# A change to a kernel

A Trainium2 kernel in raw Bass for eight cores. Each change is traced through the code before it is run; then its result is given, and at the end why.

## The inputs

From the reference program:

~~~python
kernel_name = 'mk_prb_d1_jaxref_2048_b0e0e7'
def setup_inputs(seed: int = 0):
    np.random.seed(seed)
    _w = jnp.asarray
    def _L0_attn_setup():
        import jax, jax.numpy as jnp
        import numpy as np
        key = jax.random.key(seed)
        k1, k2, k3, k4 = jax.random.split(key, 4)
        B, S, E, A = (4, 4096, 2048, 2048)
        scale = 1.0 / np.sqrt(E)
        return {'embedded': jax.random.normal(k1, (B, S, E), dtype=jnp.float32), 'Wk': jax.random.normal(k2, (A, E), dtype=jnp.float32) * scale, 'Wq': jax.random.normal(k3, (A, E), dtype=jnp.float32) * scale, 'Wv': jax.random.normal(k4, (A, E), dtype=jnp.float32) * scale}
    _L0_attn_in = _L0_attn_setup()
    def _L0_ffn_setup():
        import jax, jax.numpy as jnp
        import numpy as np
        LHS_BITS = 8
        RHS_BITS = 8
        def fake_quant(x, bits, axes):
            qmax = 2.0 ** (bits - 1) - 1.0
            amax = jnp.max(jnp.abs(x), axis=axes, keepdims=True)
            scale = jnp.where(amax > 0, amax / qmax, jnp.ones_like(amax))
            q = jnp.clip(jnp.round(x / scale), -qmax, qmax) * scale
            return x + jax.lax.stop_gradient(q - x)
        key = jax.random.key(seed)
        k1, k2, k3 = jax.random.split(key, 3)
        B, S, D, F = (4, 2048, 2048, 2048)
        x = jax.random.normal(k1, (B, S, D), dtype=jnp.float32)
        kernel = jax.random.normal(k2, (D, F), dtype=jnp.float32) * (1.0 / np.sqrt(D))
        bias = jax.random.normal(k3, (F,), dtype=jnp.float32) * 0.02
        return {'x': x, 'kernel': kernel, 'bias': bias}
    _L0_ffn_in = _L0_ffn_setup()
    _d = {
        "L0_attn_embedded": _L0_attn_in["embedded"],
        "L0_attn_Wk": _L0_attn_in["Wk"],
        "L0_attn_Wq": _L0_attn_in["Wq"],
        "L0_attn_Wv": _L0_attn_in["Wv"],
        "L0_ffn_kernel": _L0_ffn_in["kernel"],
        "L0_ffn_bias": _L0_ffn_in["bias"],
    }
    _x0 = _d["L0_attn_embedded"]
    _d["L0_attn_embedded"] = jax.random.normal(jax.random.fold_in(jax.random.key(seed), 1), (4, 4096, 2048), dtype=_x0.dtype)
    del _x0
    return _d
~~~

## The kernel

This version passes the check below. Parts that the changes do not touch are left out, as marked.

~~~python
import math
import numpy as np
from contextlib import ExitStack
import concourse.bass as bass
import concourse.mybir as mybir
from concourse.bass_utils import run_bass_kernel_spmd
F32 = mybir.dt.float32
BF16 = mybir.dt.bfloat16
AF = mybir.ActivationFunctionType
ALU = mybir.AluOpType
AX = mybir.AxisListType
S = 4096
E = 2048
NCH = E // 128
NT = S // 256
# ... lines 16 to 22 left out
POOL_W = CONST_W + 204 * KB
ORDER = [("D", 0), ("D", 1), ("F", 0), ("H", 0), ("F", 1), ("D", 2), ("H", 1), ("F", 2), ("D", 3), ("H", 2),
# ... lines 25 to 33 stand in the diff
    def __init__(self, pool_h, ps_h):
        self.f = pool_h.ap()
# ... lines 36 to 39 left out
        self.base = {"X": CONST_W, "Q": CONST_W + 64 * KB, "R": CONST_W + 128 * KB}
    def const(self, n):
        o = self.off
        self.off = o + (n + 3) // 4 * 4
        assert self.off <= CONST_W
        return self.f[:, o:o + n]
    def f32(self, region, kb, n):
        o = self.base[region] + kb * KB
        return self.f[:, o:o + n]
    def bf16(self, region, kb, n):
        o = 2 * (self.base[region] + kb * KB)
        return self.b[:, o:o + n]
    def bank(self, b, n=512):
        return self.ps[:, 512 * b:512 * b + n]
    def bankb(self, b, n=1024):
        return self.psb[:, 1024 * b:1024 * b + n]
def buffers(m):
    v = Names()
    v.identf = m.const(128)
    o = m.off
    m.const(64)
    v.identb = m.b[:, 2 * o:2 * o + 128]
    v.srow = m.const(NT)
    v.sy = m.const(NT)
    v.st6 = [m.const(24), m.const(24)]
    v.mv = [m.const(2), m.const(2)]
    v.small = [m.const(8), m.const(8)]
    v.ysmall = [m.const(4), m.const(4)]
# ... lines 68 to 84 stand in the diff
    v.nxb = m.bf16("R", 64, E)
# ... lines 86 to 94 stand in the diff
    v.y = [m.f32("R", 40 + 8 * k, E) for k in range(2)]
    v.nyb = [m.bf16("R", 56 + 4 * k, E) for k in range(2)]
    v.xo = [m.f32("X", 32 + 8 * k, E) for k in range(2)]
    v.xob = [m.bf16("X", 48 + 4 * k, E) for k in range(2)]
    v.xoT = m.bf16("X", 56, 2 * E)
    v.ring = [m.bf16("X", 16 * k, 4 * E) for k in range(4)]
    v.qo = [m.bf16("R", 16, 4 * E), m.bf16("R", 0, 4 * E)]
    v.xf = [m.f32("R", 32 + 8 * k, E) for k in range(4)]
    v.ny = [m.bf16("R", 64 + 4 * k, E) for k in range(2)]
    v.masks = m.f32("R", 72, 768)
    v.s = m.f32("Q", 0, 64 * KB).rearrange("p (b j k) -> p b j k", j=4, k=512)
    v.sb = m.bf16("Q", 0, 128 * KB).rearrange("p (b j k) -> p b j k", j=4, k=1024)
    v.tmp = [m.f32("Q", 56 + 2 * k, 512) for k in range(2)]
    return v
def semaphores(sem):
# ... lines 110 to 124 stand in the diff
    s.ring = [sem("ring%d_loaded" % k) for k in range(4)]
    s.ringw = [sem("ring%d_wv_loaded" % k) for k in range(4)]
    s.qp = [sem("qp%d_loaded" % k) for k in range(2)]
    s.xf = [sem("xin%d_loaded" % k) for k in range(4)]
    s.ny = [sem("nyin%d_loaded" % k) for k in range(2)]
    s.st = [sem("stage%d_stored" % k) for k in range(3)]
    s.xns = [sem("xn%d_stored" % k) for k in range(2)]
    s.nxs = sem("nxT_stored")
    s.xto = sem("xnT_own_stored")
# ... lines 134 to 137 left out
    s.pA = sem("pe_m_jobs")
    s.pB = sem("pe_q_jobs")
# ... lines 140 to 142 left out
    s.pF = sem("pe_pv_items")
    s.pH = sem("pe_out_jobs")
    s.ptr = sem("pe_transposed")
    s.pmx = sem("pe_max_transposed")
# ... lines 147 to 153 stand in the diff
    s.aon = sem("act_other_normalised")
    s.any = sem("act_ny_cast")
# ... lines 156 to 158 left out
    s.dch = sem("dve_chain")
    s.dbn = sem("dve_stats")
    s.dmv = sem("dve_variance")
    s.dxn = sem("dve_xn")
    s.dt = sem("dve_nx_scaled")
# ... lines 164 to 170 stand in the diff
    s.don = sem("dve_other_stats")
    s.dS = sem("dve_scores_copied")
    s.dneg = sem("dve_negmax")
# ... lines 174 to 179 stand in the diff
    return [(b, j) for b in range(2 * G + 2) for j in range(4) if b <= 2 * G or j >= 2]
def score_jobs_before(G):
# ... lines 182 to 196 left out
    n = sum(len(exps(g, i)) for g in range(G) for i in range(4))
    return n + sum(len(exps(G, i)) for i in range(j + 1))
# ... lines 199 to 204 stand in the diff
    items = []
    released = [None] * 4
    uses = {}
    def add(stage, G, part, done):
        r = len(items)
        z = (0, 1, 2, 0, 1, 3)[r] if r < 6 else (2, 0, 1, 3)[(r - 6) % 4]
        loaded = (s.ringw if stage == "H" else s.ring)[z]
        uses[(stage == "H", z)] = uses.get((stage == "H", z), 0) + 1
        items.append((stage, G, part, z, loaded, 32 * uses[(stage == "H", z)], released[z]))
        released[z] = done
    for stage, G in ORDER:
        if stage == "D":
            jobs = score_jobs(G)
            for b in range(2 * G + 2):
# ... lines 219 to 226 stand in the diff
    return items
def p_places(stage, G):
    if (stage, G) not in P_PLACES:
# ... lines 230 to 239 left out
    for stage, G in ORDER:
# ... lines 241 to 250 left out
def build_nc():
    nc = bass.Bass("TRN2", target_bir_lowering=False)
    d = Names()
    d.xo = nc.dram_tensor("xo", [NT, 128, E], F32, kind="ExternalInput").ap()
    d.xx = nc.dram_tensor("xx", [NT, 128, E], F32, kind="ExternalInput").ap()
    d.wq0 = nc.dram_tensor("wq0", [128, 16, 1024], F32, kind="ExternalInput").ap()
# ... lines 257 to 274 stand in the diff
        m = Mem(pool_h, ps_h)
        u = buffers(m)
        s = semaphores(lambda name: es.enter_context(nc.semaphore(name)))
# ... lines 278 to 293 left out
            def _(e):
                vector_program(e, m, u, s)
# ... lines 296 to 303 stand in the diff
    if released:
        q.wait_ge(released[0], released[1])
    if stage == "D":
        d3 = chunk3(dst, 512)
        q.dma_start(out=d3[:, :, 0:256], in_=d.xnTo[part]).then_inc(loaded, 16)
        q.dma_start(out=d3[:, :, 256:512], in_=d.xnTx[part]).then_inc(loaded, 16)
# ... lines 310 to 322 stand in the diff
        q.wait_ge(s.xto, 64 * (G + 1))
# ... lines 324 to 350 stand in the diff
    for n in range(4):
        load_nx(n)
    q.wait_ge(s.pB, 64)
# ... lines 354 to 364 left out
    q.wait_ge(s.aon, NT)
# ... lines 366 to 368 left out
    for r in range(3, len(items)):
        stage, G, part = items[r][0:3]
        if r == 5:
            q.wait_ge(s.xtx, 128)
            for k in range(2):
                q.wait_ge(s.xns[k], 256)
        if stage == "D" and part == 0 and G >= 2:
# ... lines 376 to 379 left out
    for j in range(4):
        q.wait_ge(s.dout, 60 + j + 1)
# ... lines 382 to 426 stand in the diff
    g.wait_ge(s.pB, 64)
    load_other(0)
    load_other(1)
    for n in range(NT):
# ... lines 431 to 437 left out
    def rows(t, z):
        return t[4 * (z // 4):4 * (z // 4) + 4, :, 512 * (z % 4):512 * (z % 4) + 512].rearrange("j p k -> p j k")
    def load_xf(t):
        g.dma_start(out=chunk3(u.xf[t % 4], 512), in_=rows(d.xo, t)).then_inc(s.xf[t % 4], 16)
    def load_ny(t):
        g.dma_start(out=chunk3(u.ny[t % 2], 512), in_=rows(d.nyS, t)).then_inc(s.ny[t % 2], 16)
    g.wait_ge(s.any, NT)
# ... lines 445 to 449 left out
    g.wait_ge(s.gadd, 4 * NT)
# ... lines 451 to 453 left out
    for t in range(15):
# ... lines 455 to 458 left out
        g.dma_start(out=rows(d.out, t), in_=chunk3(u.xf[t % 4], 512)).then_inc(s.out[t % 4], 16)
# ... lines 460 to 466 left out
def tensor_program(t, m, u, s):
    copied = [None] * 8
    def bank_free(b):
        if copied[b]:
            t.wait_ge(copied[b][0], copied[b][1])
    def transpose_tile(src, k):
        for h in range(2):
            bank_free(6 + h)
            for c in range(8):
                p = t.transpose(m.bankb(6 + h)[:, 128 * c:128 * c + 128],
# ... lines 477 to 515 stand in the diff
        if e == 0:
# ... lines 517 to 543 stand in the diff
        if f == 0:
            t.wait_ge(s.nxl[n % 4], 16 * (n // 4 + 1))
        for c in range(NCH):
            p = t.matmul(m.bank(b), u.nxl[n % 4][:, 128 * c:128 * c + 128],
                         u.nk[:, E * c + 512 * f:E * c + 512 * f + 512], start=c == 0, stop=c == NCH - 1)
        p.then_inc(s.pC, 1)
        copied[b] = (s.dC, i + 1)
# ... lines 551 to 553 left out
    t.wait_ge(s.aon, NT)
# ... lines 555 to 558 left out
    def ring_loaded():
        t.wait_ge(items[r][4], items[r][5])
        return u.ring[items[r][3]]
# ... lines 562 to 572 left out
    for stage, G in ORDER:
        places, Ge = p_places(stage, G)
        if stage == "D":
            for i, (b, j) in enumerate(score_jobs(G)):
# ... lines 577 to 583 left out
                for c in range(NCH):
                    lhs = u.qo[G % 2][:, 512 * c + 128 * j:512 * c + 128 * j + 128]
# ... lines 586 to 588 left out
                    else:
                        p = t.matmul(m.bank(bk), lhs, keys[:, c, :], start=c == 0, stop=c == NCH - 1)
                    if c == NCH - 1:
# ... lines 592 to 594 left out
                copied[bk] = (s.dS, score_jobs_before(G) + i + 1)
                if j == 3:
# ... lines 597 to 606 stand in the diff
                        rhs = u.sb[:, home(G, b), j0:4, 512 + 128 * k:512 + 128 * k + 128]
                        for e in range(4):
                            if b == 0 and k == 0:
                                bank_free(bk + e)
                            out = chunk3(m.bank(bk + e), 128)[:, j0:4, :]
# ... lines 612 to 618 stand in the diff
        else:
            for i in range(16):
                a, j = i // 4, i % 4
                bk = job_bank[(stage, G, i)]
                bank_free(bk)
# ... lines 624 to 635 left out
                copied[bk] = (s.dH, 16 * G + i + 1)
                if j == 3:
                    r += 1
def scalar_program(a, d, m, u, s):
# ... lines 640 to 669 stand in the diff
                a.wait_ge(s.xto, 16 * n)
# ... lines 671 to 688 stand in the diff
            a.wait_ge(s.xto, 16 * NT)
        if i >= 3:
            a.wait_ge(s.st[i % 3], 16 * (i // 3))
# ... lines 692 to 701 stand in the diff
        if n >= 2:
            a.wait_ge(s.nys[n % 2], 16 * (n // 2))
# ... lines 704 to 712 left out
    for n in range(NT):
        if n:
            cast_ny(n - 1)
        root(NT + n)
        a.wait_ge(s.don, n + 1)
        if n >= 2:
            a.wait_ge(s.ptr, 64 + 2 * (n - 1))
            a.wait_ge(s.xns[n % 2], 16 * (NT // 2 + n // 2))
# ... lines 721 to 727 stand in the diff
    other_transposed(NT - 1)
    job_bank, slab_bank = job_banks()
    for stage, G in ORDER:
        places, Ge = p_places(stage, G)
        for i in range(len(places)):
# ... lines 733 to 735 left out
            dst = u.sb[:, home(Ge, b), j, 512:1024]
            if half_block(Ge, j, b):
                a.activation(dst.rearrange("p (a t k) -> p a t k", a=2, t=2)[:, :, 0, :],
                             chunk3(m.bankb(6 + k % 2, 256), 128), AF.Copy).then_inc(s.aE, 1)
            else:
                a.activation(dst, m.bankb(6 + k % 2, 512), AF.Copy).then_inc(s.aE, 1)
# ... lines 742 to 750 left out
        elif stage == "F" and G:
            done = pv_items_before(G)
            for es in range(4):
                done += len(pv_items(G)) // 4
                a.wait_ge(s.pF, done)
                for e in range(4):
                    c = 4 * es + e
                    a.activation(u.qo[G % 2][:, 512 * c:512 * c + 512], m.bank(slab_bank[(G, es)] + e),
                                 AF.Copy).then_inc(s.aF, 1)
def vector_program(v, m, u, s):
    k = 0
    def stats(n, x, loaded, count):
        v.wait_ge(loaded, count)
        for q in range(4):
            p = v.bn_stats(u.st6[n % 2][:, 6 * q:6 * q + 6], x[:, 512 * q:512 * q + 512])
        p.then_inc(s.dbn, 1)
        v.wait_ge(s.dbn, n + 1)
        v.bn_aggr(u.mv[n % 2], u.st6[n % 2]).then_inc(s.dmv, 1)
    def amax_scales(k, am, am2, rec, r127, scale):
        v.scalar_tensor_tensor(am2, am, 0.0, am, op0=ALU.is_equal, op1=ALU.add).then_inc(s.dch, 1)
        v.wait_ge(s.dch, k + 1)
        v.reciprocal(rec, am2).then_inc(s.dch, 1)
        v.tensor_scalar(scale, am2, 1.0 / 127.0, None, op0=ALU.mult)
        v.wait_ge(s.dch, k + 2)
        v.tensor_scalar(r127, rec, 127.0, None, op0=ALU.mult).then_inc(s.dch, 1)
# ... lines 776 to 789 stand in the diff
        v.wait_ge(s.dch, k + 1)
        v.tensor_scalar(x, x, u.mv[n % 2][:, 0:1], rstd, op0=ALU.subtract, op1=ALU.mult).then_inc(s.dxn, 1)
        v.wait_ge(s.dxn, n + 1)
# ... lines 793 to 837 stand in the diff
    v.wait_ge(s.dch, k + 1)
    k = amax_scales(k + 1, am, am2, rec, r127, scale)
    v.tensor_scalar(u.bqb, u.bqb, r127, MAGIC, op0=ALU.mult, op1=ALU.add).then_inc(s.dch, 1)
# ... lines 841 to 847 stand in the diff
        for f in range(4):
# ... lines 849 to 851 left out
            v.scalar_tensor_tensor(y[:, 512 * f:512 * f + 512], m.bank((4 * n + f) % 6), u.srow[:, n:n + 1],
                                   u.scb[:, 512 * f:512 * f + 512], op0=ALU.mult, op1=ALU.mult).then_inc(s.dC, 1)
            if f == 0:
                stats(NT + n, u.xo[n % 2], s.xo[n % 2], 16 * (n // 2 + 1))
            if f == 1:
                sd, rstd, nmr = (u.small[n % 2][:, i:i + 1] for i in range(3))
                v.wait_ge(s.asd, NT + n + 1)
                v.reciprocal(rstd, sd).then_inc(s.dch, 1)
                v.wait_ge(s.dch, k + 1)
                v.tensor_scalar(nmr, u.mv[n % 2][:, 0:1], rstd, -1.0, op0=ALU.mult, op1=ALU.mult).then_inc(s.don, 1)
                k += 1
        v.wait_ge(s.gadd, 4 * n + 4)
        v.tensor_scalar(y, y, 0.0, 0.0, op0=ALU.max, op1=ALU.max, accum_out=am).then_inc(s.dch, 1)
        v.wait_ge(s.dch, k + 1)
        k = amax_scales(k + 1, am, am2, rec, ry, u.sy[:, n:n + 1])
        v.tensor_scalar(y, y, ry, MAGIC, op0=ALU.mult, op1=ALU.add).then_inc(s.dy, 1)
    job_bank, slab_bank = job_banks()
    v.wait_ge(s.masks, 16)
    for stage, G in ORDER:
        bm, neg, l, rsc = (z[G % 2] for z in (u.bm, u.neg, u.l, u.rsc))
        if stage == "D":
            jobs = score_jobs(G)
            first = score_jobs_before(G)
            for i, (b, j) in enumerate(jobs):
# ... lines 876 to 878 left out
                if b == 2 * G + j // 2:
                    w, o = (256, 0) if half_block(G, j, b) else (512, 256)
                    sd = u.s[:, home(G, b), j, 0:w]
                    v.tensor_add(sd, m.bank(bk, w), u.masks[:, o:o + w]).then_inc(s.dS, 1)
                    v.wait_ge(s.dS, first + i + 1)
                    v.reduce_max(acc, sd, axis=AX.X).then_inc(s.dch, 1)
# ... lines 885 to 888 left out
                if j == 3 and b >= 2 * G:
                    h = b - 2 * G
                    v.wait_ge(s.dS, first + i + 1)
                    v.wait_ge(s.dch, k)
                    v.tensor_reduce(neg[:, 2 * h:2 * h + 2], chunk3(bm, 8)[:, 2 * h:2 * h + 2, 0:b + 1], axis=AX.X,
                                    op=ALU.max, negate=True).then_inc(s.dch, 1)
                    v.wait_ge(s.dch, k + 1)
                    v.tensor_scalar(neg[:, 2 * h:2 * h + 2], neg[:, 2 * h:2 * h + 2], RSQ, None,
                                    op0=ALU.mult).then_inc(s.dneg, 1)
                    k += 1
        elif stage == "F":
            if G == 0:
                done = pv_items_before(G)
                for es in range(4):
                    done += len(pv_items(G)) // 4
                    v.wait_ge(s.pF, done)
                    for e in range(4):
                        c = 4 * es + e
                        v.tensor_copy(u.qo[G % 2][:, 512 * c:512 * c + 512],
                                      m.bank(slab_bank[(G, es)] + e)).then_inc(s.dF, 1)
        else:
            l2 = chunk3(l, 2)
            v.wait_ge(s.aexp, exps_until(G, 3))
            v.tensor_add(rsc, l2[:, :, 0], l2[:, :, 1]).then_inc(s.dch, 1)
            v.wait_ge(s.dch, k + 1)
            v.reciprocal(rsc, rsc).then_inc(s.dch, 1)
            v.wait_ge(s.dch, k + 2)
            v.tensor_scalar(rsc, rsc, 1.0e4, None, op0=ALU.mult).then_inc(s.dch, 1)
            k += 3
            for i in range(16):
# ... lines 919 to 924 left out
                v.scalar_tensor_tensor(xf, u.ny[z % 2][:, 512 * j:512 * j + 512], u.sy[:, 4 * G + j:4 * G + j + 1],
                                       xf, op0=ALU.mult, op1=ALU.add).then_inc(s.dch, 1)
                k += 1
                v.wait_ge(s.pH, h + 1)
                v.wait_ge(s.dch, k)
                v.tensor_scalar(u.tmp[h % 2], m.bank(job_bank[(stage, G, i)]), rsc[:, j:j + 1], MAGIC,
                                op0=ALU.mult, op1=ALU.add).then_inc(s.dH, 1)
                v.wait_ge(s.dH, h + 1)
                v.tensor_scalar(u.tmp[h % 2], u.tmp[h % 2], MAGIC, 1.0e-4,
                                op0=ALU.subtract, op1=ALU.mult).then_inc(s.dch, 1)
                v.wait_ge(s.dch, k + 1)
                v.tensor_add(xf, xf, u.tmp[h % 2]).then_inc(s.dout, 1)
                k += 1
def make_inputs(x, Wk, Wq, Wv, fk, fb):
    B = x.shape[0]
    wq0 = np.ascontiguousarray(Wq[:, :1024].reshape(16, 128, 1024).transpose(1, 0, 2))
# ... lines 941 to 947 stand in the diff
    zero = np.zeros((128, 128), dtype=np.float32)
    masks = []
    for par in (0, 1):
        last = zero if par else zero + np.float32(NEGBIG)
        masks.append(np.ascontiguousarray(np.concatenate([tri, last, zero, tri, zero, last], axis=1)))
    in_maps = []
    for core in range(2 * B):
# ... lines 955 to 964 left out
    for core in range(2 * B):
# ... lines 966 to 975 left out
        np.asarray(L0_attn_Wk, dtype=np.float32),
        np.asarray(L0_attn_Wq, dtype=np.float32),
        np.asarray(L0_attn_Wv, dtype=np.float32),
        np.asarray(L0_ffn_kernel, dtype=np.float32),
        np.asarray(L0_ffn_bias, dtype=np.float32))
# ... lines 981 to 985 left out
~~~

## The check

Each version is built for the chip and then run in the instruction-level simulator with its race detector on. The run must end, and the outputs must be finite and agree with the reference within bounds. A version can fail by a data race, a semaphore race, a deadlock, NaN or inf, wrong values, a read of memory that it has not written, or a refusal by the build. The simulator fills memory that was never written with NaN and refuses most reads of bytes that still belong to an earlier tile.

## Change 1, to the kernel above

~~~diff
--- before.py
+++ after.py
@@ -25,9 +25,12 @@
          ("F", 3), ("H", 3)]
 P_PLACES = {("D", 1): (0, range(4, 10), (8,)), ("H", 0): (1, range(1, 15), (8,)),
             ("H", 1): (2, range(4, 15), (5, 11)), ("H", 2): (3, range(5, 15), (4, 9, 14))}
-PIECES = [(0, 1), (1, 1), (2, 2), (4, 2), (6, 2), (8, 2), (10, 2), (12, 2), (14, 2)]
-XN_JOB = [24 + 38 * n // 15 for n in range(NT)]
+WK_PIECES = [(0, 2), (2, 2), (4, 4), (8, 4), (12, 4)]
+WQ_PIECES = [(0, 1), (1, 1), (2, 2), (4, 2), (6, 2), (8, 2), (10, 2), (12, 2), (14, 1), (15, 1)]
+A_JOBS = [(q, e) for q in range(4) for e in range(8)] + [(q, e) for e in range(8, 16) for q in range(4)]
+XN_JOB = [21 + 39 * n // 15 for n in range(NT)]
 B_BANKS = (0, 1, 2, 3, 6, 7)
+FK_BUF = (1, 2, 0, 3)
 class Names:
     pass
 class Mem:
@@ -68,17 +71,18 @@
     v.bsmall = m.const(8)
     v.eps = m.const(1)
     v.nmagic = m.const(1)
-    v.colmax = m.const(2)
-    v.colrec = m.const(2)
-    v.scales = [m.const(4), m.const(4)]
-    v.rcb = [m.const(256), m.const(256)]
+    v.colmax = m.const(1)
+    v.colrec = m.const(1)
+    v.colm2 = m.const(1)
+    v.cm = [m.const(128), m.const(128)]
+    v.ones = m.const(128)
     v.bm = [m.const(32), m.const(32)]
     v.neg = [m.const(4), m.const(4)]
     v.l = [m.const(8), m.const(8)]
     v.rsc = [m.const(4), m.const(4)]
-    v.wq0 = m.bf16("Q", 0, 16 * 1024)
-    v.wq = [m.bf16("Q", 32 + 4 * e, E) for e in range(8)]
-    v.wk = [m.bf16("R", 16 * k, 4 * E) for k in range(2)]
+    v.wk = [m.bf16("Q", 16 * k, 4 * E) for k in range(4)]
+    v.wq0 = m.bf16("R", 0, 16 * 1024)
+    v.wq = [m.bf16("X", 56, E), m.bf16("X", 60, E)] + [m.bf16("R", 16 + 4 * (k % 4), E) for k in range(6)]
     v.m = [m.bf16("X", 4 * e, E) for e in range(16)]
     v.x = [m.f32("R", 32 + 8 * k, E) for k in range(3)]
     v.xnb = [m.bf16("R", 56 + 4 * k, E) for k in range(2)]
@@ -86,9 +90,10 @@
     v.nxT = m.bf16("R", 68, E)
     v.xTs = m.bf16("R", 72, E)
     v.xnT = [m.bf16("R", 16 * k, 4 * E) for k in range(2)]
-    v.fk = [m.f32("R", 32 + 16 * k, 2 * E) for k in range(2)]
+    v.fk = [m.f32("R", 32 + 8 * k, E) for k in FK_BUF]
     v.scb = m.f32("R", 64, E)
     v.stage = [m.bf16("R", 72 + k, 512) for k in range(3)]
+    v.spread = m.f32("R", 75, 256)
     v.nk = m.bf16("Q", 0, 16 * E)
     v.bqb = m.f32("R", 32, E)
     v.nxl = [m.bf16("R", 4 * k, E) for k in range(4)]
@@ -110,15 +115,15 @@
     s = Names()
     s.ident = sem("ident_loaded")
     s.identb = sem("identb_loaded")
-    s.wq0 = [sem("wq_piece%d_loaded" % z) for z in range(len(PIECES))]
-    s.wk0 = [sem("wk_piece%d_loaded" % z) for z in range(len(PIECES))]
-    s.wq = [sem("wq%d_loaded" % e) for e in range(8)]
-    s.wk = [sem("wk%d_loaded" % k) for k in range(3)]
+    s.wq0 = [sem("wq_piece%d_loaded" % z) for z in range(len(WQ_PIECES))]
+    s.wk0 = [sem("wk_piece%d_loaded" % z) for z in range(len(WK_PIECES))]
+    s.wk1 = [sem("wk1_piece%d_loaded" % z) for z in range(4)]
+    s.wk = [sem("wk%d_loaded" % k) for k in (2, 3)]
+    s.wq = [sem("wq%d_loaded" % e) for e in range(8, 16)]
     s.x = [sem("x%d_loaded" % k) for k in range(3)]
     s.xnT = [sem("xnT%d_loaded" % k) for k in range(2)]
-    s.fk = [sem("fk%d_loaded" % k) for k in range(2)]
+    s.fk = [sem("fk%d_loaded" % k) for k in range(4)]
     s.bias = sem("bias_loaded")
-    s.rows = sem("rows_bounced")
     s.nxl = [sem("nx%d_loaded" % k) for k in range(4)]
     s.xo = [sem("xother%d_loaded" % k) for k in range(2)]
     s.masks = sem("masks_loaded")
@@ -147,7 +152,7 @@
     s.aM = sem("act_m_evicted")
     s.aQ = sem("act_q_evicted")
     s.asd = sem("act_root")
-    s.axn = sem("act_xn_cast")
+    s.asc = sem("act_scales_copied")
     s.anx = sem("act_nx_cast")
     s.atr = sem("act_transposes_copied")
     s.ank = sem("act_nk_cast")
@@ -164,7 +169,7 @@
     s.dmx = sem("dve_fk_max")
     s.drd = sem("dve_max_reduced")
     s.dsc = sem("dve_scales")
-    s.drow = sem("dve_scale_rows")
+    s.dM = sem("dve_m_evicted")
     s.dfk = sem("dve_fk_scaled")
     s.dC = sem("dve_ffn_read")
     s.dy = sem("dve_y_scaled")
@@ -174,6 +179,7 @@
     s.dF = sem("dve_pv_copied")
     s.dH = sem("dve_out_read")
     s.dout = sem("dve_out_ready")
+    s.gxn = sem("pool_xn_cast")
     s.gadd = sem("pool_bias_added")
     return s
 def score_jobs(G):
@@ -199,6 +205,8 @@
 def pv_items(G):
     nb = 2 * G + 2
     return [(es, b, min(4, nb - b)) for es in range(4) for b in range(0, nb, 4)]
+def pv_per_item(G):
+    return 2 if G == 0 else 1
 def pv_items_before(G):
     return sum(len(pv_items(g)) for g in range(G))
 def ring_items(s):
@@ -219,8 +227,10 @@
                 done = 1 + max(i for i, job in enumerate(jobs) if job[0] == b)
                 add("D", G, b, (s.pD, score_jobs_before(G) + done))
         elif stage == "F":
-            for i, part in enumerate(pv_items(G)):
-                add("F", G, part, (s.pF, pv_items_before(G) + i + 1))
+            n = pv_per_item(G)
+            parts = pv_items(G)
+            for i in range(0, len(parts), n):
+                add("F", G, parts[i], (s.pF, pv_items_before(G) + i + n))
         else:
             for a in range(4):
                 add("H", G, a, (s.pH, 16 * G + 4 * a + 4))
@@ -257,18 +267,17 @@
     d.wq1 = nc.dram_tensor("wq1", [8, 128, 16, 128], F32, kind="ExternalInput").ap()
     d.wk = nc.dram_tensor("wk", [4, 128, 16, 512], F32, kind="ExternalInput").ap()
     d.wv = nc.dram_tensor("wv", [4, 128, 16, 512], F32, kind="ExternalInput").ap()
-    d.fker = nc.dram_tensor("fker", [8, 128, 16, 256], F32, kind="ExternalInput").ap()
+    d.fker = nc.dram_tensor("fker", [16, 128, 16, 128], F32, kind="ExternalInput").ap()
     d.fbias = nc.dram_tensor("fbias", [1, E], F32, kind="ExternalInput").ap()
     d.masks = nc.dram_tensor("masks", [128, 768], F32, kind="ExternalInput").ap()
     d.ident = nc.dram_tensor("ident", [128, 128], F32, kind="ExternalInput").ap()
     d.out = nc.dram_tensor("out", [NT, 128, E], F32, kind="ExternalOutput").ap()
-    d.xnS = nc.dram_tensor("xnS", [S, E], BF16, kind="Internal").ap()
+    d.xnS = nc.dram_tensor("xnS", [4, 128, S // 128, 512], BF16, kind="Internal").ap()
     d.xnTo = nc.dram_tensor("xnTo", [8, 128, 16, 256], BF16, kind="Internal").ap()
     d.xnTx = nc.dram_tensor("xnTx", [8, 128, 16, 256], BF16, kind="Internal").ap()
     d.qpS = nc.dram_tensor("qpS", [4, 128, 16, 512], BF16, kind="Internal").ap()
     d.nxS = nc.dram_tensor("nxS", [NT, 128, E], BF16, kind="Internal").ap()
     d.nyS = nc.dram_tensor("nyS", [NT, 128, E], BF16, kind="Internal").ap()
-    d.rowS = nc.dram_tensor("rowS", [8, 4, 128], F32, kind="Internal").ap()
     with ExitStack() as es:
         pool_h = es.enter_context(nc.sbuf_tensor("pool", [128, POOL_W], F32))
         ps_h = es.enter_context(nc.psum_tensor("pspool", [128, 4096], F32))
@@ -296,8 +305,6 @@
     return nc
 def chunk3(ap, k):
     return ap.rearrange("p (c k) -> p c k", k=k)
-def chunk3(ap, k):
-    return ap.rearrange("p (c k) -> p c k", k=k)
 def ring_load(q, d, u, item):
     stage, G, part, z, loaded, _, released = item
     dst = u.ring[z]
@@ -310,13 +317,16 @@
     elif stage == "F":
         es, b, nb = part
         for h in range(2):
-            rows = d.xnS[512 * b + 256 * nb * h:512 * b + 256 * nb * (h + 1), 512 * es:512 * es + 512]
-            q.dma_start(out=chunk3(dst[:, 1024 * nb * h:1024 * nb * (h + 1)], 512),
-                        in_=rows.rearrange("(k p) e -> p k e", p=128)).then_inc(loaded, 16)
+            n = 2 * nb * pv_per_item(G)
+            slab, k = (es + h, 4 * b) if G == 0 else (es, 4 * b + n * h)
+            q.dma_start(out=chunk3(dst[:, 512 * n * h:512 * n * (h + 1)], 512),
+                        in_=d.xnS[slab, :, k:k + n, :]).then_inc(loaded, 16)
     else:
         for h in range(2):
             q.dma_start(out=chunk3(dst[:, 4096 * h:4096 * h + 4096], 512),
                         in_=d.wv[part, :, 8 * h:8 * h + 8, :]).then_inc(loaded, 16)
+def store_xn(q, d, s, src, k, kt):
+    q.dma_start(out=d.xnS[:, :, kt, :].rearrange("s p k -> p s k"), in_=chunk3(src, 512)).then_inc(s.xns[k % 2], 16)
 def sync_program(q, d, u, s):
     q.dma_start(out=u.identf, in_=d.ident).then_inc(s.ident, 16)
     def load_xnT(G):
@@ -324,27 +334,32 @@
         for b in (2 * G, 2 * G + 1):
             q.dma_start(out=chunk3(u.xnT[G % 2], 512)[:, :, 256 * (b % 2):256 * (b % 2) + 256],
                         in_=d.xnTo[b]).then_inc(s.xnT[G % 2], 16)
-    def bounce_scales(z):
-        q.wait_ge(s.drow, z + 1)
-        q.dma_start(out=d.rowS[z], in_=u.rcb[z % 2][0:4, 0:128]).then_inc(s.rows, 16)
-        q.wait_ge(s.rows, 48 * z + 16)
-        for h, dst in ((0, u.scb[:, 256 * z:256 * z + 256]), (2, u.rcb[z % 2])):
-            q.dma_start(out=dst, in_=d.rowS[z:z + 1, h:h + 2, :].rearrange("o h p -> o (h p)").partition_broadcast(128)
-                        ).then_inc(s.rows, 16)
+    def load_x(n):
+        if n >= 3:
+            q.wait_ge(s.anx, n - 2)
+        q.dma_start(out=u.x[n % 3], in_=d.xo[n]).then_inc(s.x[n % 3], 16)
     def load_nx(n):
         q.dma_start(out=u.nxl[n % 4], in_=d.nxS[n]).then_inc(s.nxl[n % 4], 16)
     def load_qp(G):
         q.dma_start(out=u.qo[G % 2], in_=d.qpS[G].rearrange("p c k -> p (c k)")).then_inc(s.qp[G % 2], 16)
-    q.wait_ge(s.pA, 48)
-    load_xnT(0)
+    q.wait_ge(s.wk[0], 16)
+    load_x(0)
+    load_x(1)
+    q.wait_ge(s.wk[1], 16)
+    load_x(2)
+    for n in range(NT):
+        if 3 <= n + 2 < NT:
+            load_x(n + 2)
+        q.wait_ge(s.gxn, n + 1)
+        store_xn(q, d, s, u.xnb[n % 2], n, 4 * (n // 2) + n % 2)
+        if n == 10:
+            q.wait_ge(s.pA, 48)
+            load_xnT(0)
     q.wait_ge(s.pA, 64)
     load_xnT(1)
-    for z in range(8):
-        bounce_scales(z)
-        if z in (1, 4):
-            G = 2 if z == 1 else 3
-            q.wait_ge(s.pB, 16 * (G - 1))
-            load_xnT(G)
+    for G in (2, 3):
+        q.wait_ge(s.pB, 16 * (G - 1))
+        load_xnT(G)
     items = ring_items(s)
     q.wait_ge(s.pB, 48)
     q.wait_ge(s.nxs, 16 * NT)
@@ -382,45 +397,76 @@
         q.dma_start(out=d.out[NT - 4 + j, :, 1536:2048], in_=u.xf[3][:, 512 * j:512 * j + 512]).then_inc(s.outl, 16)
     q.wait_ge(s.outl, 64)
 def gpsimd_program(g, d, u, s):
-    def load_wq(e):
-        g.dma_start(out=chunk3(u.wq[e], 128), in_=d.wq1[e]).then_inc(s.wq[e], 16)
-    def load_wk(q):
-        g.dma_start(out=chunk3(u.wk[q % 2], 512), in_=d.wk[q]).then_inc(s.wk[q - 1], 16)
-    def load_x(n):
-        if n >= 3:
-            g.wait_ge(s.anx, n - 2)
-        g.dma_start(out=u.x[n % 3], in_=d.xo[n]).then_inc(s.x[n % 3], 16)
-    for z, (c, n) in enumerate(PIECES):
+    def load_wk0(z):
+        c, n = WK_PIECES[z]
         g.dma_start(out=chunk3(u.wk[0][:, 512 * c:512 * (c + n)], 512), in_=d.wk[0, :, c:c + n, :]
                     ).then_inc(s.wk0[z], 16)
+    def load_wq0(z):
+        c, n = WQ_PIECES[z]
         g.dma_start(out=chunk3(u.wq0[:, 1024 * c:1024 * (c + n)], 1024), in_=d.wq0[:, c:c + n, :]
                     ).then_inc(s.wq0[z], 16)
-    for e in range(8):
+    def load_wq(e):
+        g.dma_start(out=chunk3(u.wq[e - 8], 128), in_=d.wq1[e - 8]).then_inc(s.wq[e - 8], 16)
+    def cast_xn(n):
+        g.wait_ge(s.dxn, n + 1)
+        if n >= 2:
+            g.wait_ge(s.ptr, 4 * (n - 2) + 2)
+            g.wait_ge(s.xns[n % 2], 16 * (n // 2))
+        g.tensor_copy(u.xnb[n % 2], u.x[n % 3]).then_inc(s.gxn, 1)
+    load_wk0(0)
+    load_wq0(0)
+    load_wq0(1)
+    load_wk0(1)
+    load_wq0(2)
+    load_wk0(2)
+    load_wq0(3)
+    load_wq0(4)
+    load_wk0(3)
+    load_wq0(5)
+    load_wq0(6)
+    load_wk0(4)
+    load_wq0(7)
+    load_wq0(8)
+    load_wq0(9)
+    for z in range(4):
+        g.dma_start(out=chunk3(u.wk[1][:, 2048 * z:2048 * z + 2048], 512), in_=d.wk[1, :, 4 * z:4 * z + 4, :]
+                    ).then_inc(s.wk1[z], 16)
+    for k in (2, 3):
+        g.dma_start(out=chunk3(u.wk[k], 512), in_=d.wk[k]).then_inc(s.wk[k - 2], 16)
+    load_wq(8)
+    load_wq(9)
+    g.dma_start(out=u.identb, in_=d.ident).then_inc(s.identb, 16)
+    for n in range(5):
+        cast_xn(n)
+    g.wait_ge(s.pA, 32)
+    for e in range(10, 14):
         load_wq(e)
-    load_wk(1)
-    for n in range(3):
-        load_x(n)
-    g.dma_start(out=u.identb, in_=d.ident).then_inc(s.identb, 16)
-    g.wait_ge(s.pA, 16)
-    load_wk(2)
-    for n in range(3, 6):
-        load_x(n)
-    g.wait_ge(s.pA, 32)
-    load_wk(3)
-    for n in range(6, NT):
-        load_x(n)
+    for n in range(5, 10):
+        cast_xn(n)
+    g.wait_ge(s.pA, 44)
+    load_wq(14)
+    cast_xn(10)
+    g.wait_ge(s.pA, 48)
+    load_wq(15)
     def load_fk(z):
-        g.dma_start(out=chunk3(u.fk[z % 2], 256), in_=d.fker[z]).then_inc(s.fk[z % 2], 16)
-    g.wait_ge(s.anx, NT)
+        g.dma_start(out=chunk3(u.fk[z % 4], 128), in_=d.fker[z]).then_inc(s.fk[z % 4], 16)
+    for n in range(11, 15):
+        cast_xn(n)
+    g.wait_ge(s.anx, 14)
     load_fk(0)
-    g.wait_ge(s.ptr, 4 * NT)
+    cast_xn(15)
+    g.wait_ge(s.anx, 15)
+    load_fk(1)
+    g.wait_ge(s.anx, 16)
+    load_fk(2)
+    g.wait_ge(s.ptr, 4 * NT - 2)
     for k in range(2):
         g.wait_ge(s.xns[k], 128)
-    load_fk(1)
-    for z in range(2, 8):
-        g.wait_ge(s.ank, z - 1)
+    load_fk(3)
+    for z in range(4, 16):
+        g.wait_ge(s.ank, z - 3)
         load_fk(z)
-    g.wait_ge(s.ank, 7)
+    g.wait_ge(s.ank, 15)
     g.dma_start(out=u.bqb, in_=d.fbias.partition_broadcast(128)).then_inc(s.bias, 16)
     def load_other(n):
         g.dma_start(out=u.xo[n % 2], in_=d.xx[n]).then_inc(s.xo[n % 2], 16)
@@ -477,39 +523,52 @@
                                 src[:, 1024 * h + 128 * c:1024 * h + 128 * c + 128], u.identb)
             p.then_inc(s.ptr, 1)
             copied[6 + h] = (s.atr, k + h + 1)
-    for z, (c0, n) in enumerate(PIECES):
-        t.wait_ge(s.wk0[z], 16)
-        t.wait_ge(s.wq0[z], 16)
-        for c in range(c0, c0 + n):
+    def m_evicted(i):
+        if i < 16:
+            return (s.dM if i % 2 else s.aM, i // 2 + 1)
+        return (s.aM, i - 7)
+    for q in range(2):
+        for c in range(NCH):
+            if q == 0:
+                for z, (c0, n) in enumerate(WK_PIECES):
+                    if c == c0:
+                        t.wait_ge(s.wk0[z], 16)
+                for z, (c0, n) in enumerate(WQ_PIECES):
+                    if c == c0:
+                        t.wait_ge(s.wq0[z], 16)
+            elif c % 4 == 0:
+                t.wait_ge(s.wk1[c // 4], 16)
             for e in range(8):
+                if c == 0:
+                    bank_free(e)
                 p = t.matmul(m.bank(e), u.wq0[:, 1024 * c + 128 * e:1024 * c + 128 * e + 128],
-                             u.wk[0][:, 512 * c:512 * c + 512], start=c == 0, stop=c == NCH - 1)
+                             u.wk[q][:, 512 * c:512 * c + 512], start=c == 0, stop=c == NCH - 1)
                 if c == NCH - 1:
                     p.then_inc(s.pA, 1)
-                    copied[e] = (s.aM, e + 1)
-    for i in range(8, 64):
-        q, e, b = i // 16, i % 16, i % 6
+                    copied[e] = m_evicted(8 * q + e)
+    for i in range(16, 64):
+        (q, e), b = A_JOBS[i], i % 6
         bank_free(b)
-        if q == 0:
+        if i in (16, 24):
+            t.wait_ge(s.wk[q - 2], 16)
+        if e >= 8 and q == 0:
             t.wait_ge(s.wq[e - 8], 16)
-        elif e == 0:
-            t.wait_ge(s.wk[q - 1], 16)
         for c in range(NCH):
             lhs = u.wq0[:, 1024 * c + 128 * e:1024 * c + 128 * e + 128] if e < 8 else \
                 u.wq[e - 8][:, 128 * c:128 * c + 128]
-            p = t.matmul(m.bank(b), lhs, u.wk[q % 2][:, 512 * c:512 * c + 512], start=c == 0, stop=c == NCH - 1)
+            p = t.matmul(m.bank(b), lhs, u.wk[q][:, 512 * c:512 * c + 512], start=c == 0, stop=c == NCH - 1)
         p.then_inc(s.pA, 1)
-        copied[b] = (s.aM, i + 1)
+        copied[b] = m_evicted(i)
+        if i - 2 in XN_JOB:
+            n = XN_JOB.index(i - 2)
+            t.wait_ge(s.anx, n + 1)
+            transpose_tile(u.nxb, 4 * n + 2)
         if i in XN_JOB:
             n = XN_JOB.index(i)
             if n == 0:
                 t.wait_ge(s.identb, 16)
-            t.wait_ge(s.axn, n + 1)
+            t.wait_ge(s.gxn, n + 1)
             transpose_tile(u.xnb[n % 2], 4 * n)
-        if i - 1 in XN_JOB:
-            n = XN_JOB.index(i - 1)
-            t.wait_ge(s.anx, n + 1)
-            transpose_tile(u.nxb, 4 * n + 2)
     for i in range(64):
         G, e, b = i // 16, i % 16, B_BANKS[i % 6]
         bank_free(b)
@@ -517,27 +576,30 @@
             t.wait_ge(s.xnT[G % 2], 32 * (G // 2 + 1))
         for c in range(NCH):
             if i == 0 and c == NCH - 1:
-                t.wait_ge(s.aM, 64)
+                t.wait_ge(s.aM, 56)
+                t.wait_ge(s.dM, 8)
             p = t.matmul(m.bank(b), u.m[c][:, 128 * e:128 * e + 128], u.xnT[G % 2][:, 512 * c:512 * c + 512],
                          start=c == 0, stop=c == NCH - 1)
         p.then_inc(s.pB, 1)
         copied[b] = (s.aQ, i + 1)
-        if i % 6 == 1 and 7 <= i <= 49:
-            z = i // 6 - 1
+        if i % 3 == 2 and i <= 47:
+            z = i // 3
             if z == 0:
                 t.wait_ge(s.ident, 16)
             t.wait_ge(s.dmx, z + 1)
             bank_free(4 + z % 2)
+            if z >= 2:
+                t.wait_ge(s.asc, z - 1)
+            t.transpose(m.bank(4 + z % 2, 128), u.cm[z % 2], u.identf).then_inc(s.pmx, 1)
+        if i % 3 == 1 and 4 <= i <= 49:
+            z = (i - 4) // 3
+            t.wait_ge(s.dsc, z + 1)
             for h in range(2):
-                p = t.transpose(m.bank(4 + z % 2)[:, 128 * h:128 * h + 128],
-                                u.scb[:, 256 * z + 128 * h:256 * z + 128 * h + 128], u.identf)
+                p = t.transpose(m.bank(4 + z % 2)[:, 128 + 128 * h:256 + 128 * h], u.spread[:, 128 * h:128 * h + 128],
+                                u.identf)
             p.then_inc(s.pmx, 1)
-        if i % 6 == 2 and 8 <= i <= 50:
-            z = i // 6 - 1
-            t.wait_ge(s.dsc, z + 1)
-            t.transpose(m.bank(4 + z % 2)[0:4, 256:384], u.scales[z % 2], u.identf).then_inc(s.pmx, 1)
-            copied[4 + z % 2] = (s.drow, z + 1)
-    t.wait_ge(s.ank, 8)
+            copied[4 + z % 2] = (s.dfk, z + 1)
+    t.wait_ge(s.ank, 16)
     for i in range(64):
         n, f, b = i // 4, i % 4, i % 6
         bank_free(b)
@@ -597,10 +659,10 @@
                     r += 1
         elif stage == "F":
             t.wait_ge(s.aE, p_groups_before(G + 1))
-            for es, b0, nb in pv_items(G):
+            for i, (es, b0, nb) in enumerate(pv_items(G)):
                 last = b0 + nb == 2 * G + 2
                 bk = slab_bank[(G, es)]
-                xn = chunk3(ring_loaded(), 512)
+                xn = chunk3(ring_loaded(), 512)[:, 8 * (es % 2) if G == 0 else 0:16, :]
                 for b in range(b0, b0 + nb):
                     for k in range(4):
                         j0 = 0 if b < 2 * G else 2 * (b - 2 * G) + k % 2
@@ -612,7 +674,7 @@
                             p = t.matmul(out, xn[:, 4 * (b - b0) + k, 128 * e:128 * e + 128], rhs,
                                          start=b == 0 and k == 0, stop=last and b == b0 + nb - 1 and k == 3)
                 p.then_inc(s.pF, 1)
-                r += 1
+                r += (i + 1) % pv_per_item(G) == 0
                 if last:
                     for e in range(4):
                         copied[bk + e] = pv_copied(s, G, 4 * es + e)
@@ -640,30 +702,28 @@
     def root(n):
         a.wait_ge(s.dmv, n + 1)
         a.activation(u.small[n % 2][:, 0:1], u.mv[n % 2][:, 1:2], AF.Sqrt, bias=1e-5).then_inc(s.asd, 1)
-    def store_xn(src, k, kt):
-        a.dma_start(out=d.xnS[128 * kt:128 * kt + 128, :], in_=src).then_inc(s.xns[k % 2], 16)
     def copy_transposed(dst, k):
         for h in range(2):
             a.wait_ge(s.ptr, k + h + 1)
             a.activation(dst[:, 8 * h:8 * h + 8, :], chunk3(m.bankb(6 + h), 128), AF.Copy).then_inc(s.atr, 1)
         a.wait_ge(s.atr, k + 2)
-    def cast_xn(n):
-        a.wait_ge(s.dxn, n + 1)
-        if n >= 2:
-            a.wait_ge(s.ptr, 4 * (n - 2) + 2)
-            a.wait_ge(s.xns[n % 2], 16 * (n // 2))
-        a.activation(u.xnb[n % 2], u.x[n % 3], AF.Copy).then_inc(s.axn, 1)
-        a.wait_ge(s.axn, n + 1)
-        store_xn(u.xnb[n % 2], n, 4 * (n // 2) + n % 2)
     def cast_nx(n):
         a.wait_ge(s.dt, n + 1)
         if n:
             a.wait_ge(s.ptr, 4 * n)
         a.activation(u.nxb, u.x[n % 3], AF.Copy, bias=-MAGIC).then_inc(s.anx, 1)
     for i in range(64):
-        a.wait_ge(s.pA, i + 1)
-        a.activation(u.m[i % 16][:, 512 * (i // 16):512 * (i // 16) + 512], m.bank(i if i < 8 else i % 6),
-                     AF.Copy).then_inc(s.aM, 1)
+        if i >= 16 or i % 2 == 0:
+            q, e = A_JOBS[i]
+            a.wait_ge(s.pA, i + 1)
+            a.activation(u.m[e][:, 512 * q:512 * q + 512], m.bank(i % 8 if i < 16 else i % 6), AF.Copy
+                         ).then_inc(s.aM, 1)
+        if i - 2 in XN_JOB:
+            n = XN_JOB.index(i - 2)
+            if n:
+                a.wait_ge(s.nxs, 16 * n)
+            copy_transposed(chunk3(u.nxT, 128), 4 * n + 2)
+            a.dma_start(out=d.nxS[n], in_=u.nxT).then_inc(s.nxs, 16)
         if i in XN_JOB:
             n = XN_JOB.index(i)
             if n:
@@ -671,18 +731,9 @@
             copy_transposed(chunk3(u.xTs, 128), 4 * n)
             a.dma_start(out=d.xnTo[n // 2, :, :, 128 * (n % 2):128 * (n % 2) + 128],
                         in_=chunk3(u.xTs, 128)).then_inc(s.xto, 16)
-        if i - 1 in XN_JOB:
-            n = XN_JOB.index(i - 1)
-            if n:
-                a.wait_ge(s.nxs, 16 * n)
-            copy_transposed(chunk3(u.nxT, 128), 4 * n + 2)
-            a.dma_start(out=d.nxS[n], in_=u.nxT).then_inc(s.nxs, 16)
+            cast_nx(n)
         if i + 3 in XN_JOB:
             root(XN_JOB.index(i + 3))
-        if i + 2 in XN_JOB:
-            cast_xn(XN_JOB.index(i + 2))
-        if i + 1 in XN_JOB:
-            cast_nx(XN_JOB.index(i + 1))
     for i in range(64):
         a.wait_ge(s.pB, i + 1)
         if i == 0:
@@ -692,10 +743,16 @@
         a.activation(u.stage[i % 3], m.bank(B_BANKS[i % 6]), AF.Copy).then_inc(s.aQ, 1)
         a.wait_ge(s.aQ, i + 1)
         a.dma_start(out=d.qpS[i // 16, :, i % 16, :], in_=u.stage[i % 3]).then_inc(s.st[i % 3], 16)
-        if i % 6 == 2 and 14 <= i <= 56:
-            z = (i - 14) // 6
+        if i % 3 == 2 and 5 <= i <= 50:
+            z = (i - 5) // 3
+            a.wait_ge(s.pmx, 2 * z + 2)
+            if z == 0:
+                a.wait_ge(s.nxs, 16 * NT)
+            a.activation(u.scb[:, 128 * z:128 * z + 128], m.bank(4 + z % 2)[:, 256:384], AF.Copy).then_inc(s.asc, 1)
+        if i % 3 == 2 and 8 <= i <= 53:
+            z = (i - 8) // 3
             a.wait_ge(s.dfk, z + 1)
-            a.activation(chunk3(u.nk, E)[:, :, 256 * z:256 * z + 256], chunk3(u.fk[z % 2], 256), AF.Copy,
+            a.activation(chunk3(u.nk, E)[:, :, 128 * z:128 * z + 128], chunk3(u.fk[z % 4], 128), AF.Copy,
                          bias=-MAGIC).then_inc(s.ank, 1)
     def cast_ny(n):
         a.wait_ge(s.dy, n + 1)
@@ -721,7 +778,7 @@
         a.activation(u.xob[n % 2], u.xo[n % 2], AF.Identity, scale=u.small[n % 2][:, 1:2],
                      bias=u.small[n % 2][:, 2:3]).then_inc(s.aon, 1)
         a.wait_ge(s.aon, n + 1)
-        store_xn(u.xob[n % 2], n, 4 * (n // 2) + 2 + n % 2)
+        store_xn(a, d, s, u.xob[n % 2], n, 4 * (n // 2) + 2 + n % 2)
         if n:
             other_transposed(n - 1)
     cast_ny(NT - 1)
@@ -776,14 +833,17 @@
         v.wait_ge(s.dch, k + 3)
         return k + 3
     v.memset(u.eps, 1e-5)
+    v.memset(u.ones, 1.0)
     v.memset(u.nmagic, -MAGIC)
     v.memset(u.l[0], 0.0)
     v.memset(u.l[1], 0.0)
-    stats(0, u.x[0], s.x[0], 16)
+    for i in range(1, 16, 2):
+        q, e = A_JOBS[i]
+        v.wait_ge(s.pA, i + 1)
+        v.tensor_copy(u.m[e][:, 512 * q:512 * q + 512], m.bank(i % 8)).then_inc(s.dM, 1)
     for n in range(NT):
-        if n + 1 < NT:
-            stats(n + 1, u.x[(n + 1) % 3], s.x[(n + 1) % 3], 16 * ((n + 1) // 3 + 1))
         x = u.x[n % 3]
+        stats(n, x, s.x[n % 3], 16 * (n // 3 + 1))
         sd, rstd, am, am2, rec, r127 = (u.small[n % 2][:, i:i + 1] for i in (0, 1, 3, 4, 5, 6))
         v.wait_ge(s.asd, n + 1)
         v.reciprocal(rstd, sd).then_inc(s.dch, 1)
@@ -793,45 +853,42 @@
         v.reduce_max(am, x, axis=AX.X, apply_absolute_value=True).then_inc(s.dch, 1)
         v.wait_ge(s.dch, k + 2)
         k = amax_scales(k + 2, am, am2, rec, r127, u.srow[:, n:n + 1])
-        v.wait_ge(s.axn, n + 1)
+        v.wait_ge(s.gxn, n + 1)
         v.tensor_scalar(x, x, r127, MAGIC, op0=ALU.mult, op1=ALU.add).then_inc(s.dt, 1)
     def slab_max(z):
-        if z == 0:
-            v.wait_ge(s.ptr, 4 * NT)
-            v.wait_ge(s.nxs, 16 * NT)
-        v.wait_ge(s.fk[z % 2], 16 * (z // 2 + 1))
-        v.tensor_reduce(u.scb[:, 256 * z:256 * z + 256], u.fk[z % 2].rearrange("p (c f) -> p f c", c=16), axis=AX.X,
+        v.wait_ge(s.fk[z % 4], 16 * (z // 4 + 1))
+        if z >= 2:
+            v.wait_ge(s.pmx, 2 * z - 3)
+        v.tensor_reduce(u.cm[z % 2], u.fk[z % 4].rearrange("p (c f) -> p f c", c=16), axis=AX.X,
                         op=ALU.max, apply_absolute_value=True).then_inc(s.dmx, 1)
     def slab_scales(z, k):
-        sc = u.scales[z % 2]
         v.wait_ge(s.pmx, 2 * z + 1)
-        v.tensor_reduce(u.colmax, chunk3(m.bank(4 + z % 2, 256), 128), axis=AX.X, op=ALU.max).then_inc(s.drd, 1)
+        v.reduce_max(u.colmax, m.bank(4 + z % 2, 128), axis=AX.X).then_inc(s.drd, 1)
         v.wait_ge(s.drd, z + 1)
-        v.scalar_tensor_tensor(u.colmax, u.colmax, 0.0, u.colmax, op0=ALU.is_equal, op1=ALU.add).then_inc(s.dch, 1)
+        if z == 0:
+            v.wait_ge(s.xto, 16 * NT)
+        v.scalar_tensor_tensor(u.colm2, u.colmax, 0.0, u.colmax, op0=ALU.is_equal, op1=ALU.add).then_inc(s.dch, 1)
         v.wait_ge(s.dch, k + 1)
-        v.reciprocal(u.colrec, u.colmax).then_inc(s.dch, 1)
-        v.tensor_scalar(sc[:, 0:2], u.colmax, 1.0 / 127.0, None, op0=ALU.mult)
+        v.reciprocal(u.colrec, u.colm2).then_inc(s.dch, 1)
+        v.tensor_scalar(u.spread[:, 128:256], u.ones, u.colm2, 1.0 / 127.0, op0=ALU.mult, op1=ALU.mult)
         v.wait_ge(s.dch, k + 2)
-        v.tensor_scalar(sc[:, 2:4], u.colrec, 127.0, None, op0=ALU.mult).then_inc(s.dsc, 1)
-        v.wait_ge(s.pmx, 2 * z + 2)
-        v.tensor_copy(u.rcb[z % 2][0:4, 0:128], m.bank(4 + z % 2)[0:4, 256:384]).then_inc(s.drow, 1)
+        v.tensor_scalar(u.spread[:, 0:128], u.ones, u.colrec, 127.0, op0=ALU.mult, op1=ALU.mult).then_inc(s.dsc, 1)
         return k + 2
     def slab_quant(z, k):
-        x = chunk3(u.fk[z % 2], 256)
-        v.wait_ge(s.rows, 48 * (z + 1))
-        v.tensor_tensor(x, x, u.rcb[z % 2].rearrange("p (o f) -> p o f", o=1).broadcast_to([128, 16, 256]),
-                        op=ALU.mult).then_inc(s.dch, 1)
+        x = chunk3(u.fk[z % 4], 128)
+        v.wait_ge(s.pmx, 2 * z + 2)
+        v.tensor_tensor(x, x, m.bank(4 + z % 2)[:, 128:256].rearrange("p (o f) -> p o f", o=1).broadcast_to(
+            [128, 16, 128]), op=ALU.mult).then_inc(s.dch, 1)
         v.wait_ge(s.dch, k + 1)
         v.tensor_scalar(x, x, MAGIC, None, op0=ALU.add).then_inc(s.dfk, 1)
         return k + 1
     slab_max(0)
-    k = slab_scales(0, k)
-    for z in range(8):
-        if z + 1 < 8:
-            slab_max(z + 1)
+    slab_max(1)
+    for z in range(16):
+        k = slab_scales(z, k)
+        if z + 2 < 16:
+            slab_max(z + 2)
         k = slab_quant(z, k)
-        if z + 1 < 8:
-            k = slab_scales(z + 1, k)
     am, am2, rec, r127, scale = (u.bsmall[:, i:i + 1] for i in range(5))
     v.wait_ge(s.bias, 16)
     v.reduce_max(am, u.bqb, axis=AX.X, apply_absolute_value=True).then_inc(s.dch, 1)
@@ -841,7 +898,7 @@
     v.wait_ge(s.dch, k + 1)
     v.tensor_scalar(u.bqb, u.bqb, MAGIC, scale, op0=ALU.subtract, op1=ALU.mult).then_inc(s.dch, 1)
     k += 2
-    v.wait_ge(s.ank, 8)
+    v.wait_ge(s.ank, 16)
     for n in range(NT):
         y = u.y[n % 2]
         am, am2, rec, ry = (u.ysmall[n % 2][:, i:i + 1] for i in range(4))
@@ -941,7 +998,7 @@
     wq1 = np.ascontiguousarray(Wq[:, 1024:].reshape(16, 128, 8, 128).transpose(2, 1, 0, 3))
     wk = np.ascontiguousarray(Wk.reshape(16, 128, 4, 512).transpose(2, 1, 0, 3))
     wv = np.ascontiguousarray(Wv.T.reshape(16, 128, 4, 512).transpose(2, 1, 0, 3))
-    fk = np.ascontiguousarray(fk.reshape(16, 128, 8, 256).transpose(2, 1, 0, 3))
+    fk = np.ascontiguousarray(fk.reshape(16, 128, 16, 128).transpose(2, 1, 0, 3))
     fb = np.ascontiguousarray(fb.reshape(1, E))
     ident = np.eye(128, dtype=np.float32)
     tri = np.where(np.arange(128)[None, :] <= np.arange(128)[:, None], 0.0, NEGBIG).astype(np.float32)
~~~

### Trace

1. The hunks, in order.
- Constants: `PIECES` splits into `WK_PIECES` and `WQ_PIECES`. `A_JOBS`, a new `XN_JOB` and `FK_BUF` appear.
- Buffers: `rcb` and `scales` go; `cm`, `ones`, `colm2` and `spread` (R 75) come. `wk` moves to Q and `wq0` to R 0..32. `wq` sits in X 56, X 60 and R 16..32, and `fk` becomes four 8 KiB slots.
- Semaphores: `wk1`, `asc`, `dM`, `gxn` are new; `axn`, `drow`, `rows` go.
- Ring: F items at G=0 pair up, and `xnS` is laid out as [4,128,32,512].
- Sync takes `load_x` and the own-half `store_xn`. GpSimd takes `cast_xn`.
- Tensor: A runs two 8-bank passes. Scales return by PE transposes in banks 4 and 5.
- Scalar evicts even jobs below 16 and copies `scb`. Vector evicts the odd ones.
- Host: `fker` becomes [16,128,16,128].

2. Space. `wk[3]` ends at Q 64. `stage` fills R 72..75 and `spread` (256 fp32, 1 KiB) R 75..76, the end of the pool (204 - 128 = 76). Constants shrink: 512 columns of `rcb` against 384 for `cm` and `ones`.

3. Does a `wq` load overwrite live data? `wq[2..5]` lie on the upper half of `wq0`. Jobs with e < 8 are 0..31, and `g.wait_ge(s.pA, 32)` precedes loads 10 to 13. Load 14 reuses R 16 from e=10 (jobs 40..43) behind `pA, 44`; load 15 reuses R 20 from e=11 (jobs 44..47) behind `pA, 48`. X 56 and X 60 are also `m[14]` and `m[15]`, first written at jobs 56 and 60, after e=8 and e=9 end at job 39. `xnT[0]` at R 0..16 comes after `pA, 48`, `xnT[1]` after 64. All are separated.

4. Eviction counts. Job 14 gives (`aM`, 8), job 15 (`dM`, 8), job 16 (`aM`, 9), job 63 (`aM`, 56). The totals match `t.wait_ge(s.aM, 56)` and `t.wait_ge(s.dM, 8)`. The second pass calls `bank_free(e)` at c=0.
B's first matmuls, c=0..14, precede those waits. Could they read `m[14]` columns 0..127 too soon? They come from job 56. `bank_free(0)` waits for job 60, (`aM`, 53), and ACT is FIFO. The DVE-written odd rows were covered when the first transpose freed bank 7 at `dM` 8.

5. The x pipeline. `XN_JOB` is 21, 23, 26, 28, 31, 34, 36, 39, 41, 44, 47, 49, 52, 54, 57, 60; the late transposes reach job 62. At spacing 2 (job 23), both PE and ACT take nx of tile 0 before xn of tile 1, so `ptr` and `atr` counts agree.
First trips: ACT at 18 issues root 0. At 20, root 1 needs `dmv` 2, hence DVE finished with tile 0, hence `gxn` 1. `cast_xn(0)` needs only `dxn` 1, so there is no cycle. Tile 3 loads after `anx` 1, issued at ACT 21; root 3 is at 25.

6. Can GpSimd's inserted pA waits close a cycle? Casts 0..4 precede `pA, 32`; PE first needs `gxn` 6 after job 34. Cast 9 precedes `pA, 44`, and its root is at ACT 41. Cast 10 follows 44; root 11 at ACT 46 needs it. Cast 11 follows 48; root 12 is at 49. Sync's stop at n=10 has already loaded tile 12 and stored tile 10; tile 13 is needed at ACT 51. Cast 15 sits after `anx, 14`, issued at ACT 54, while its root is at 57. Each wait is met by earlier work.

7. `fk` over x. `fk[0]` is x[1], last tile 13, behind `anx` 14. `fk[1]` is x[2], tile 14, behind 15. `fk[2]` is x[0], tile 15, behind 16. `fk[3]` is both `xnb`, behind `ptr` 62 and both `xns` at 128; `ptr` 62 is exactly the xn transpose of tile 15. Reloads wait `ank, z - 3`, the cast of z-4. `bqb` at R 32 is slot z=14, behind `ank` 15.

8. Scales, layout. `cm` transposed puts column f on partition f. `spread` repeats its reciprocal and scale along the row; transposed back, every partition holds the 128 values, at bank columns 128..255 and 256..383. `slab_quant` reads the first, `scb` takes the second. The values match. `ones` is memset by DVE long before, with waited DVE increments between.
`pmx`: cm 0 at i=2 gives 1, spread 0 at i=4 gives 2, cm 1 at i=5 gives 3; the last are i=47 and i=49, giving 32. Rewriting `cm` waits `pmx, 2 * z - 3`. Rewriting `spread` follows pmx 2z+1, after the previous spread transpose. At z=0 the xTs bytes under it wait `xto, 16 * NT`; `scb` over nxb/nxT waits `nxs, 16 * NT`, with all `ptr` counts already met on ACT.

9. Progress in B. At i=8 PE wants `dmx` 3, `dfk` 1, `asc` 1; ACT issues asc 1 at i=5. DVE goes scales 0, max 2, quant 0. At i=14 `dmx` 5 needs fk load 4, behind `ank` 1 from ACT i=8. At the end, ank 16 comes at ACT 53. Nothing circular.

10. Banks 4 and 5 now have two readers. After pmx 2z+2, DVE runs `slab_quant` on columns 128..255 and ACT copies 256..383 of the same bank. What orders the two reads? No semaphore does. The Trainium skill's PSUM page counts two engines reading one bank and quadrant at once as a collision. For bytes, reads cannot conflict, and the later PE write waits for both `dfk` and `asc`.
In time: the spread transpose ends after job 3z+4, and DVE is then free or finishing a slab max. ACT reads only after job 3z+5 is evicted, 16 matmuls of 512 columns later, about 3.4 µs by the TensorE page. The quant multiply over 2048 fp32 takes about 2.3 µs (Vector page). The windows normally miss each other, though a late fk load could shift them. This stays a possible bank conflict.

11. Ring. G=0: items (0,0,2) and (2,0,2), n=8, two slabs into 4096-element halves. PE slices `8 * (es % 2)` and advances r every second part; the release is `pF` i+2. For G=1 nb=4, n=8, blocks 4b+8h match the old rows. Order D0 (r=0,1), D1 (r=2..5), F0 (r=6,7) keeps F behind the xns wait at r=5. `store_xn` writes block kt in the matching layout.

12. Operands. The pool cast touches SBUF only. `tensor_tensor` has one PSUM input. fp32 loads without a cast go on sync, casting ones on GpSimd. After C begins, `ank` 16 also covers the `asc` copies.

13. Weighing. No certain fault was found. The one open place is the unordered pair of reads in banks 4/5, which conflicts only if both run at once, and step 10 puts them apart. The riskiest new byte access is `fk[3]` over `xnb`, closed by `g.wait_ge(s.ptr, 4 * NT - 2)` and the xns waits. The forecast is a pass, with a PSUM bank conflict as the leading alternative.

Verdict before the run: it passes the check (chance of passing: 70 in 100).

### Result

The version failed with a data race.

~~~text
PsumBankConflict: PSUM bank conflict (core 0): Activation READ(pspool) and the earlier DVE READ(pspool) both use PSUM bank 4, partitions 0-31, and nothing orders them: the earlier instruction is DVE instruction #230 and engine Activation is only synchronized with DVE instructions through #228.
Prior Instruction I-10897 : DVE TensorTensor out=[dt.float32@pool_set+43984:[[53200, 128], [1, 2048]]] in=[dt.float32@pool_set+43984:[[53200, 128], [1, 2048]], dt.float32@pspool_set+2176:[[4096, 128], [0, 16], [1, 128]]] op=AluOpType.mult  update:S[dve_chain]++1
Current Instruction I-9595 : ACT Activation out=[dt.float32@pool_set+50128:[[53200, 128], [1, 128]]] in=[dt.float32@pspool_set+2304:[[4096, 128], [1, 128]], 0, 1, 0] func=ActivationFunctionType.Copy  update:S[act_scales_copied]++1
~~~

## Trying a fix

Step 10 found this. I-10897 is `slab_quant`'s multiply, DVE #230, and I-9595 is the `scb` copy. Both read bank 4, but Activation knows DVE only through #228. Adding a `dfk` wait before the copy orders every slab's pair.

~~~diff
--- before.py
+++ after.py
@@ -747,4 +747,5 @@
             z = (i - 5) // 3
             a.wait_ge(s.pmx, 2 * z + 2)
+            a.wait_ge(s.dfk, z + 1)
             if z == 0:
                 a.wait_ge(s.nxs, 16 * NT)
~~~

`dfk` z+1 follows the multiply through a `dch` wait, and PE's next write to the bank waits for `dfk` and `asc`. The new risk is a cycle: at i=3z+5, quant z needs `pmx` 2z+2 from PE's i=3z+4, and `slab_max(z + 2)` needs `ank` z-1 from ACT's i=3z+2. Both come earlier. A second fault hidden behind this one, in the moved buffers, remains the larger risk. Chance of passing: 87 in 100.

The patched version passed the check.

The pass bears out the cause: `dfk` z+1 orders the multiply before the copy in every slab. The patch cures the fault, though it was not run on a chip. It gives up the overlap of the copy with both steps of `slab_quant`. The copy could instead follow the existing `dfk` wait at i=3z+8. "PE's next write to the bank waits for `dfk` and `asc`" fails for slabs 14 and 15, where `ank, 16` covers the copy.

## Why change 1 failed

Two engines' accesses to one PSUM bank and quadrant need an order, even if both only read, disjoint columns. The PSUM page measured ScalarE-read against VectorE-read colliding, colliding readers mostly getting wrong data, so on a chip the pair is unsafe whenever the two overlap in time. Whether they overlap there has not been run. Before the change only DVE read these banks in B; `scb` came back through `rowS` by DMA.

The trace in hindsight. Step 10 reached the exact pair, wrote "No semaphore does", and then argued it away: "The windows normally miss each other". It assumed that estimated durations could stand in for an order. The check runs a race detector, and an estimate of about 3.4 µs against 2.3 µs is no edge. Step 13 then held that the pair "conflicts only if both run at once" and ranked as "the leading alternative" what the detector reports from missing synchronization.

The estimate was also conditional, since `slab_max(z + 2)` precedes `slab_quant(z, k)` and waits for a load, as step 10 itself half conceded.

Steps 4 and 7 hold when recounted. Step 9 shows progress only and closes nothing about the bank. Step 12 is too broad in sending fp32 loads without a cast to sync: `load_fk` and `load_other` are such loads and stay on GpSimd, which is harmless here.

To carry over. When a change gives a PSUM bank a second reading engine, look for an order between the two readers of one quadrant, direct or through a chain of waits, even where columns are disjoint and both only read; a shared wait on the PE producer, or a timing gap, is not an order.
